# A change to a kernel

A Trainium2 kernel in raw Bass. Each change is traced through the code before it is run; then its result is given, and at the end why.

## The inputs

From the reference program:

~~~python
kernel_name = 'mk_adaln_ffn_d1_seqx_r4_70ee34'
~~~

The reference program's inputs, by name, type and shape:

~~~text
x: float32 [64, 64, 512]
itok_B_0_7: int32 [64]
fside_8xS_0: float32 [8, 64]
L0_cond_weights: float32 [8, 64, 64]
L0_ffn_gate_weight: float32 [16, 512]
L0_ffn_expert_bias: float32 [16]
L0_ffn_gate_proj: float32 [16, 256, 512]
L0_ffn_up_proj: float32 [16, 256, 512]
L0_ffn_down_proj: float32 [16, 512, 256]
L0_ffn_shared_gate: float32 [256, 512]
L0_ffn_shared_up: float32 [256, 512]
L0_ffn_shared_down: float32 [512, 256]
~~~

## The kernel

This version passes the check below. Parts that the changes do not touch are left out, as marked.

~~~python
from contextlib import ExitStack
import concourse.bass as bass
from concourse import mybir
F32 = mybir.dt.float32
F32R = mybir.dt.float32r
I32 = mybir.dt.int32
U32 = mybir.dt.uint32
ALU = mybir.AluOpType
ACT = mybir.ActivationFunctionType
AX = mybir.AxisListType
P = 128
B, C, H = 64, 64, 512
N = B * C
NT = N // P
E, TOPK = 16, 4
NG, GS, TOPG = 4, 4, 2
SCALING = 2.5
I = 256
HK, IK = H // P, I // P
UP = HK * 2 * I
EW = UP + IK * H
BC = 8
NB = NT // BC
SPLITS = 3
NS = 8
# ... lines 26 to 32 stand in the diff
        self.rnd, self.slot = rnd, slot
    def __add__(self, d):
        return Tile(self.rnd + (self.slot + d) // RING, (self.slot + d) % RING)
    def done(self, d=0):
        return self.rnd * RING + (self.slot + d)
def tile_at(n):
# ... lines 39 to 55 stand in the diff
        def ps(name):
            return ctx.enter_context(nc.psum_tensor(name, [P, 512], F32))
        def sem(name):
            return ctx.enter_context(nc.semaphore(name))
        ident = sb("ident", [P, P])
        before = sb("before", [P, P])
        ones = sb("ones", [P, P])
        key16 = sb("key16", [P, E])
        iota_lane = sb("iota_lane", [P, P])
# ... lines 65 to 71 stand in the diff
        subj1h = sb("subj1h", [NS, B])
# ... lines 73 to 76 left out
        raw_w = sb("raw_w", [P, 2 * EW])
        split_w = sb("split_w", [P, SPLITS * 2 * EW], F32R)
        cond_sb = sb("cond_sb", [P, NS * C])
        x_ring = sb("x_ring", [P, RING, H])
        cw_ring = sb("cw_ring", [P, RING, P])
        tok_ring = sb("tok_ring", [P, RING, H + E])
        aT = sb("aT", [P, 2, H])
        xT_hi = sb("xT_hi", [P, 2, H], F32R)
        xT_lo = sb("xT_lo", [P, 2, H], F32R)
# ... lines 86 to 95 stand in the diff
        biased, t0, chosen = passing[0], passing[1], passing[2:]
# ... lines 97 to 114 left out
        n_used = sb("n_used", [P, 1])
# ... lines 116 to 119 left out
        begun = sb("begun", [E, NR])
        running = sb("running", [E, NR])
# ... lines 122 to 139 stand in the diff
        pad_tmp = sb("pad_tmp", [P, NR])
        psT = [ps(f"psT{i}") for i in range(2)]
        psGU = [ps(f"psGU{i}") for i in range(2)]
        psY = [ps(f"psY{i}") for i in range(2)]
        psH = ps("psH")
        psM = ps("psM")
        consts = sem("consts")
        pool_step = sem("pool_step")
# ... lines 148 to 156 stand in the diff
        weights_ready = sem("weights_ready")
# ... lines 158 to 162 left out
        bias_ready = sem("bias_ready")
# ... lines 164 to 170 stand in the diff
        scored = sem("scored")
# ... lines 172 to 174 left out
        order_ready = sem("order_ready")
# ... lines 176 to 179 left out
        table_done = sem("table_done")
# ... lines 181 to 191 stand in the diff
        silu_ready = sem("silu_ready")
        hid_ready = sem("hid_ready")
        hid_xposed = sem("hid_xposed")
        hidT_ready = sem("hidT_ready")
        down_done = sem("down_done")
        y_ready = sem("y_ready")
# ... lines 198 to 211 stand in the diff
        @block.sync
        def _(sp):
            sp.dma_start(itok_row[:], itok.unsqueeze(0)).then_inc(small_loaded, 16)
            sp.dma_start(itok8[:], itok.partition_broadcast(NS)).then_inc(small_loaded, 16)
            for half in range(2):
                sp.dma_start(fside2[:, half * C:(half + 1) * C], fside).then_inc(small_loaded, 16)
                sp.dma_start(cond_sb[half * C:(half + 1) * C, :].rearrange("c (n d) -> c n d", d=C),
                             cond_w.rearrange("n c d -> c n d")).then_inc(small_loaded, 16)
            sp.dma_start(gate_sb[:], gate_w).then_inc(small_loaded, 16)
            sp.dma_start(ebias[:], expert_bias.partition_broadcast(P)).then_inc(small_loaded, 16)
            def load_x(t, n):
                if n is None or n >= RING:
                    sp.wait_ge(cond_done, t.done(1 - RING))
# ... lines 225 to 231 stand in the diff
                    sp.dma_start(raw_w[:, 0:EW], ffn_w[E]).then_inc(shared_loaded, 16)
                sp.wait_ge(h_ready, t.done(1))
                sp.dma_start(rows(t, h_rows), tok_ring[:, t.slot, 0:H]).then_inc(h_stored[t.slot], 16)
            run_tiles(sp, 0, RING, NT // RING - 2, RING, cond_step)
            for s in range(RING):
                sp.wait_ge(h_stored[s], 16 * (NT // RING))
            def load_h(t):
                sp.dma_start(tok_ring[:, t.slot, 0:H], rows(t, h_rows)).then_inc(h_loaded[t.slot], 16)
            def load_residual(t):
                sp.dma_start(x_ring[:, t.slot, :], rows(t, x_rows)).then_inc(x_loaded[t.slot], 16)
            sp.wait_ge(cond_done, NT)
            for n in range(RING):
                load_residual(tile_at(n))
            sp.wait_ge(a_xposed, NT)
            for n in range(RING - 1):
# ... lines 247 to 287 stand in the diff
            def link(ins):
                count[0] += 1
                ins.then_inc(pool_step, 1)
                pool.wait_ge(pool_step, count[0])
# ... lines 292 to 295 left out
            link(pool.affine_select(out=ident[:], in_=ident[:], compare_op=ALU.not_equal, fill=1.0,
                                    base=0, pattern=[[-1, P]], channel_multiplier=1))
            link(pool.affine_select(out=before[:], in_=ones[:], compare_op=ALU.is_gt, fill=0.0,
                                    base=0, pattern=[[1, P]], channel_multiplier=-1))
            def iota(t, step, base, per_partition):
                link(pool.iota(t[:], [[step, t.shape[1]]], base=base, channel_multiplier=per_partition,
                               allow_small_or_imprecise_dtypes=True))
            iota(key16, -1, E, 0)
            iota(iota_lane, 1, 0, 0)
# ... lines 305 to 317 stand in the diff
                    if half == 0 and (n is None or n >= RING):
                        pool.wait_ge(cond_done, t.done(1 - RING))
                        pool.sem_inc(pool_clear, 1)
                    a, b = half * C, half * C + C
                    pool.tensor_copy(cw_ring[a:b, t.slot, a:b],
# ... lines 323 to 332 stand in the diff
            pool.dma_start(h_rows[0:N, H:H + E].rearrange("(c p) e -> p c e", p=P), weights_te[:]
                           ).then_inc(weights_stored, 16)
            split_low(1, 1, 1)
            split_low(0, 2, 2)
# ... lines 337 to 401 stand in the diff
                        act.wait_ge(h_stored[t.slot], t.rnd * 16)
                        act.wait_ge(a_xposed, t.done(1 - RING))
                    act.activation(tok_ring[:, t.slot, 0:H], psY[t.slot % 2][:], ACT.Identity,
                                   bias=bias_tok[:, bass.ds(t.done(), 1)]).then_inc(h_ready, 1)
# ... lines 406 to 416 left out
            def copy_xT(t, n):
                act.wait_ge(xposed, t.done(1))
                if n is None or n >= 2:
                    act.wait_ge(gu_done, t.done(-1))
                act.activation(xT_hi[:, t.slot % 2, :], psT[t.slot % 2][:], ACT.Copy).then_inc(xhi_ready, 1)
            def copy_hidT(t, n):
                act.wait_ge(hid_xposed, t.done(1))
# ... lines 424 to 470 stand in the diff
            act.wait_ge(expert_tab, 1)
            ffn(ROUTED, LAST, True)
        @block.tensor
        def _(pe):
# ... lines 475 to 482 left out
            def transposes(dst, src, parts):
# ... lines 484 to 490 stand in the diff
                    if n is None or n >= 2:
                        pe.wait_ge(h_ready, t.done(-1))
                    pe.matmul(psY[t.slot % 2][:], cw_ring[:, t.slot, :], x_ring[:, t.slot, :],
                              start=True, stop=True).then_inc(cond_done, 1)
                if n is None or 1 <= n <= NT:
# ... lines 496 to 499 left out
                    transposes(psT[u.slot % 2], tok_ring[:, u.slot, 0:H], HK).then_inc(a_xposed, 1)
# ... lines 501 to 508 left out
            run_tiles(pe, *COND, cond_step)
            pe.wait_ge(scored, NT)
            pe.wait_ge(mask_ready, NB)
# ... lines 512 to 522 stand in the diff
                else:
                    pe.wait_ge(h_loaded[t.slot], (t.rnd + 1) * 16)
                if n is None or n >= 2:
                    pe.wait_ge(xT_ready, t.done(-1))
                transposes(psT[t.slot % 2], tok_ring[:, t.slot, 0:H], HK).then_inc(xposed, 1)
            def xpose_hid(t, n):
                pe.wait_ge(hid_ready, t.done(1))
                if n is None or n >= 1:
                    pe.wait_ge(hidT_ready, t.done())
                transposes(psH, hid[:, t.slot % 2, :], IK).then_inc(hid_xposed, 1)
            def weights(t, routed):
                if not routed:
                    return lambda col: split_w[:, col:col + H]
                at = pe.value_load(woff[0:1, bass.ds(t.done(-NT), 1)], min_val=0, max_val=(SPLITS - 1) * 2 * EW)
                return lambda col: split_w[:, bass.ds(at + col, H)]
            def split_product(dst, high, low, slot, parts, w, col):
                for k in range(parts):
                    c = slice(k * P, (k + 1) * P)
                    for a, at in ((high, 0), (high, EW), (low, 0)):
                        mm = pe.matmul(dst, a[:, slot, c], w(at + col + k * H), start=(k == 0 and a is high and at == 0),
                                       stop=(k == parts - 1 and a is low))
# ... lines 544 to 551 stand in the diff
                split_product(psGU[t.slot % 2][:], xT_hi, xT_lo, t.slot % 2, HK, w, 0).then_inc(gu_done, 1)
            def down(t, n, w):
                pe.wait_ge(hidT_ready, t.done(1))
                if n is None or n >= 2:
                    pe.wait_ge(y_ready, t.done(-1))
                split_product(psY[t.slot % 2][:], hidT_hi, hidT_lo, t.slot % 2, IK, w, UP).then_inc(down_done, 1)
            def fill_slots(t, n):
                pe.wait_ge(entry_ready, t.done(1))
                for k in range(TOPK):
                    mm = pe.matmul(psM[:, 0:NRP], lane1h[:, t.slot % 2, k, :], entry[:, t.slot % 2, k, :],
                                   start=(n == 0 and k == 0), stop=(n == NT - 1 and k == TOPK - 1),
                                   skip_group_check=True)
# ... lines 564 to 592 stand in the diff
        @block.vector
        def _(v):
            count, before_loop = [0], [0]
            def link(ins):
                count[0] += 1
                ins.then_inc(dve, 1)
                v.wait_ge(dve, before_loop[0] + count[0])
            def tt(o, a, b, op):
                link(v.tensor_tensor(o, a, b, op))
# ... lines 602 to 614 left out
            def pick(onehot, values, n, keys, again):
                val, one, tmp = per_chunk(values, n), per_chunk(onehot, n), per_chunk(t1[:, 0:BC * n], n)
# ... lines 617 to 670 left out
            src, dst = t0, t1
            d = 1
            while d < NT:
                v.tensor_copy(dst[:, 0:d * E], src[:, 0:d * E])
                tt(dst[:, d * E:], src[:, d * E:], src[:, 0:(NT - d) * E], ALU.add)
                src, dst = dst, src
# ... lines 677 to 728 left out
            v.wait_ge(turns_summed, 1)
# ... lines 730 to 762 stand in the diff
                v.tensor_tensor(xT_lo[:, t.slot % 2, :], psT[t.slot % 2][:], xT_hi[:, t.slot % 2, :].bitcast(F32),
                                ALU.subtract).then_inc(xT_ready, 1)
            def split_hid(t):
                v.wait_ge(hidhi_ready, t.done(1))
                v.tensor_tensor(hidT_lo[:, t.slot % 2, :], psH[:, 0:I], hidT_hi[:, t.slot % 2, :].bitcast(F32),
                                ALU.subtract).then_inc(hidT_ready, 1)
            def mix(t, n, expert):
                v.wait_ge(silu_ready, t.done(1))
                if n is None or n >= 2:
                    v.wait_ge(hid_xposed, t.done(-1))
                half = t.slot % 2
                gate, up = silu[:, half, :], psGU[half][:, I:2 * I]
                if expert is None:
                    ins = v.tensor_tensor(hid[:, half, :], gate, up, ALU.mult)
                else:
                    ins = v.scalar_tensor_tensor(out=hid[:, half, :], in0=gate,
# ... lines 779 to 800 stand in the diff
                    v.wait_ge(table_done, t.done(-1))
                half = t.slot % 2
                lanes = slot_lane[:, bass.ds(c, 1), :].rearrange("p o k -> p (o k)")
                v.tensor_tensor(lane1h[:, half], iota_lane[:].unsqueeze(1).to_broadcast([P, TOPK, P]),
                                lanes.unsqueeze(2).to_broadcast([P, TOPK, P]), ALU.is_equal)
                for k in range(TOPK):
                    ins = v.tensor_scalar(entry[:, half, k, :], iota_tile[:],
# ... lines 808 to 852 stand in the diff
def kernel(x, itok_B_0_7, fside_8xS_0, L0_cond_weights, L0_ffn_gate_weight, L0_ffn_expert_bias,
# ... lines 854 to 863 left out
    down = np.concatenate([L0_ffn_down_proj, np.asarray(L0_ffn_shared_down)[None]])
# ... lines 865 to 874 left out
    }
# ... lines 876 to 882 stand in the diff
~~~

## The check

Each version is built for the chip and then run in the instruction-level simulator with its race detector on. The run must end, and the outputs must be finite and agree with the reference within bounds. A version can fail by a data race, a semaphore race, a deadlock, NaN or inf, wrong values, a read of memory that it has not written, or a refusal by the build. The simulator fills memory that was never written with NaN and refuses most reads of bytes that still belong to an earlier tile. The race detector takes semaphore waits and drains, with what follows from them, as order. Queue order serves between TensorE's matmuls and transposes, except in the row-tile case below; on another engine it does not order a compute instruction's write after an earlier compute instruction's read, whatever the distance. It also counts as data races, when nothing orders them, two engines on one PSUM bank and 32-partition quadrant, reads included; two matmuls from different row tiles of one tiling mode into one bank and quadrant; and two Pool instructions in which different Q7 cores both read or both write the same 16 partitions, the cores being counted from each operand's start partition. A wait on an engine's compute instruction covers its earlier compute instructions. Most reads of SBUF or PSUM bytes last written under another tensor's name are refused, padding included.

## Change 1, to the kernel above

~~~diff
--- before.py
+++ after.py
@@ -26,7 +26,12 @@
 NR = (N * TOPK + E * (P - 1)) // P
 NRP = NR + NR % 2
 RING = 8
-AHEAD = 6
+YRING = 4
+AHEAD = 9
+PADS = 2 * P
+PIECES = 3
+PW = EW // PIECES
+SP_LEAD = 3
 BIG = 3.0e38
 class Tile:
     def __init__(self, rnd, slot):
@@ -39,17 +44,18 @@
     return Tile(n // RING, n % RING)
 def run_tiles(eng, first, head, rounds, tail, step):
     for n in range(first, first + head):
-        step(tile_at(n), n)
+        step(tile_at(n), n, n - first)
     start = first + head
     unroll = 2 if rounds % 2 == 0 else 1
     with eng.Fori(0, rounds // unroll) as turn:
         for j in range(unroll * RING):
-            step(Tile(turn * unroll + (start + j) // RING, (start + j) % RING), None)
-    for n in range(start + RING * rounds, start + RING * rounds + tail):
-        step(tile_at(n), n)
+            step(Tile(turn * unroll + (start + j) // RING, (start + j) % RING), None, j)
+    start += RING * rounds
+    for n in range(start, start + tail):
+        step(tile_at(n), n, n - start)
 def build(nc, x, itok, fside, cond_w, gate_w, expert_bias, ffn_w, out):
     x_rows = x.rearrange("b c t -> (b c) t")
-    h_rows = nc.dram_tensor("h_rows", [N + P, H + E], F32).ap()
+    h_rows = nc.dram_tensor("h_rows", [N + PADS, H + E], F32).ap()
     with ExitStack() as ctx:
         def sb(name, shape, dt=F32):
             return ctx.enter_context(nc.sbuf_tensor(name, shape, dt))
@@ -65,7 +71,7 @@
         iota_tile = sb("iota_tile", [P, NRP])
         iota_full = sb("iota_full", [P, NT])
         token1 = sb("token1", [P, NT])
-        pad_row = sb("pad_row", [P, 1])
+        pad_rows = sb("pad_rows", [P, NRP])
         part_no = sb("part_no", [P, 1])
         itok_row = sb("itok_row", [1, B], I32)
         itok8 = sb("itok8", [NS, B], I32)
@@ -86,10 +92,8 @@
         silu, hid = aT[:, :, 0:I], aT[:, :, I:2 * I]
         hidT_hi = sb("hidT_hi", [P, 2, I], F32R)
         hidT_lo = sb("hidT_lo", [P, 2, I], F32R)
-        y_ring = sb("y_ring", [P, RING, H])
+        y_ring = sb("y_ring", [P, YRING, H])
         zeros = y_ring[:].rearrange("p r h -> p (r h)")[:, 0:H + E]
-        gidx_s = [sb(f"gidx{s}", [P, 1], U32) for s in range(RING)]
-        sidx_s = [sb(f"sidx{s}", [P, 1], U32) for s in range(RING)]
         scores = sb("scores", [P, NT * E])
         passing = [raw_w[:, EW + k * NT * E:EW + (k + 1) * NT * E] for k in range(TOPK + 2)]
         assert (TOPK + 2) * NT * E <= EW
@@ -122,18 +126,21 @@
         takes = sb("takes", [E, E + SPLITS + 1])
         n_tiles = sb("n_tiles", [1, 1])
         turn_f = sb("turn_f", [1, NR + 1])
+        first_f = sb("first_f", [1, NR])
         prep_f = sb("prep_f", [1, NR])
         prep_t = sb("prep_t", [1, NR])
+        raw_t = sb("raw_t", [1, NR])
         order = sb("order", [1, E + SPLITS + 1], I32)
         eid = sb("eid", [1, NR], I32)
-        turn_i = sb("turn_i", [1, NR], I32)
+        turn_i = sb("turn_i", [1, NR + PIECES - 1], I32)
         woff = sb("woff", [1, NR], I32)
         need = sb("need", [1, NR], I32)
-        live = sb("live", [1, E + 1], I32)
-        prep_odd = sb("prep_odd", [1, NR], I32)
-        prep_third = sb("prep_third", [1, NR], I32)
-        opens = sb("opens", [1, NR], I32)
-        prep = sb("prep", [1, NR], I32)
+        first4 = sb("first4", [1, NR], I32)
+        raw_prev = sb("raw_prev", [1, NR + SP_LEAD], I32)
+        prep_odd = sb("prep_odd", [1, NR + PIECES - 1], I32)
+        prep_third = sb("prep_third", [1, NR + PIECES - 1], I32)
+        prep = sb("prep", [1, NR + PIECES - 1], I32)
+        prep_any = sb("prep_any", [1, NR], I32)
         lane1h = sb("lane1h", [P, 2, TOPK, P], F32R)
         entry = sb("entry", [P, 2, TOPK, NRP], F32R)
         idx_all = sb("idx_all", [P, NR], U32)
@@ -148,9 +155,8 @@
         small_loaded = sem("small_loaded")
         raw_loaded = sem("raw_loaded")
         shared_loaded = sem("shared_loaded")
-        high_ready = sem("high_ready")
-        low_a_done = sem("low_a_done")
-        low_b_done = sem("low_b_done")
+        high_ready = [sem(f"high_ready{j}") for j in range(PIECES)]
+        low_done = [sem(f"low_done{j}") for j in range(PIECES)]
         x_loaded = [sem(f"x_loaded{s}") for s in range(RING)]
         x_in = [sem(f"x_in{s}") for s in range(RING)]
         cond_w_ready = sem("cond_w_ready")
@@ -164,7 +170,6 @@
         cond_done = sem("cond_done")
         h_ready = sem("h_ready")
         h_stored = [sem(f"h_stored{s}") for s in range(RING)]
-        pads_stored = sem("pads_stored")
         a_xposed = sem("a_xposed")
         a_xT_ready = sem("a_xT_ready")
         logits_done = sem("logits_done")
@@ -181,11 +186,13 @@
         slots_ready = sem("slots_ready")
         h_loaded = [sem(f"h_loaded{s}") for s in range(RING)]
         gathered = [sem(f"gathered{s}") for s in range(RING)]
-        out_stored = [sem(f"out_stored{s}") for s in range(RING)]
-        scattered = [sem(f"scattered{s}") for s in range(RING)]
-        idx_copied = sem("idx_copied")
+        out_stored = [sem(f"out_stored{s}") for s in range(YRING)]
+        scattered = [sem(f"scattered{s}") for s in range(YRING)]
+        scatter_ok = sem("scatter_ok")
         pool_clear = sem("pool_clear")
         sp_clear = sem("sp_clear")
+        act_clear = sem("act_clear")
+        dve_clear = sem("dve_clear")
         xposed = sem("xposed")
         xT_ready = sem("xT_ready")
         gu_done = sem("gu_done")
@@ -198,14 +205,16 @@
         SMALL = 8 * 16
         COND = (0, RING, NT // RING - 1, 2)
         SHARED = (0, RING, NT // RING - 2, RING)
-        TURNS = (NR - AHEAD - RING) // RING
-        ROUTED = (NT, NR - AHEAD - RING * TURNS, TURNS, AHEAD)
+        TURNS = (NR - RING) // RING // 2 * 2
+        ROUTED = (NT, NR - RING * TURNS - 1, TURNS, 1)
         LAST = NT + NR - 1
         FIRST_LOADS = [0, 2, NT - RING]
-        assert FIRST_LOADS[2] >= NT - SHARED[3] and (E - len(FIRST_LOADS)) % 2
+        assert FIRST_LOADS[2] >= NT - SHARED[3]
         def split_slot(odd, third, start=0, size=EW):
             return (raw_w[:, bass.ds(odd * EW + start, size)], split_w[:, bass.ds(third * (2 * EW) + start, size)],
                     split_w[:, bass.ds(third * (2 * EW) + (EW + start), size)])
+        def y_round(t):
+            return t.rnd * (RING // YRING) + t.slot // YRING
         def rows(t, ap):
             return ap[bass.ds(t.done() * P, P), 0:H]
         block = ctx.enter_context(nc.Block())
@@ -225,7 +234,7 @@
                 sp.dma_start(x_ring[:, t.slot, :], rows(t, x_rows)).then_inc(x_in[t.slot], 16)
             for n in range(RING):
                 load_x(tile_at(n), n)
-            def cond_step(t, n):
+            def cond_step(t, n, j):
                 if n is None or n + RING < NT:
                     load_x(t + RING, None if n is None else n + RING)
                 elif n + RING == NT:
@@ -247,41 +256,51 @@
                 load_h(tile_at(n))
             def load_raw(turn, odd):
                 expert = sp.value_load(order[0:1, bass.ds(turn, 1)], min_val=0, max_val=E - 1)
-                sp.dma_start(raw_w[:, odd * EW:(odd + 1) * EW],
+                sp.dma_start(raw_w[:, bass.ds(odd * EW, EW)],
                              ffn_w[bass.ds(expert, 1), :, :].rearrange("o p w -> (o p) w")
                              ).then_inc(raw_loaded, 16)
             sp.wait_ge(order_ready, 1)
-            def shared_step(t, n):
+            def shared_step(t, n, j):
                 if n in FIRST_LOADS:
                     turn = 1 + FIRST_LOADS.index(n)
                     if turn > 1:
                         sp.wait_ge(raw_loaded, 16 * (turn - 1))
-                        sp.wait_ge(low_a_done, turn - 1)
-                        sp.wait_ge(low_b_done, turn - 1)
+                        for j in range(PIECES):
+                            sp.wait_ge(low_done[j], turn - 1)
                     load_raw(turn, turn % 2)
                 if n is None or n + RING - 1 < NT:
                     if n is None or n > 0:
                         sp.wait_ge(xposed, t.done())
                     load_h(t + (RING - 1))
                 sp.wait_ge(y_ready, t.done(1))
-                sp.dma_start(rows(t, out), y_ring[:, t.slot, :]).then_inc(out_stored[t.slot], 16)
+                sp.dma_start(rows(t, out), y_ring[:, t.slot % YRING, :]).then_inc(out_stored[t.slot % YRING], 16)
                 if n is None or n + RING < NT:
                     load_residual(t + RING)
             run_tiles(sp, *SHARED, shared_step)
             sp.wait_ge(expert_tab, 1)
-            def turn_step(turn, odd):
-                with sp.If(sp.value_load(live[0:1, bass.ds(turn, 1)], min_val=0, max_val=1)):
-                    sp.wait_ge(raw_loaded, (turn + -1) * 16)
+            def next_raw(r):
+                last_turn = sp.value_load(raw_prev[0:1, bass.ds(r, 1)], min_val=0, max_val=E - 1)
+                with sp.If(last_turn):
+                    sp.wait_ge(raw_loaded, last_turn * 16)
                     sp.sem_inc(sp_clear, 1)
-                    sp.wait_ge(low_a_done, turn + -1)
+                    for k in range(PIECES):
+                        sp.wait_ge(low_done[k], last_turn)
+                        sp.sem_inc(sp_clear, 1)
+                    load_raw(last_turn + 1, (last_turn + 1) & 1)
+            for r in range(SP_LEAD):
+                next_raw(r)
+            def routed_step(t, n, j):
+                r = t.done(-NT)
+                next_raw(r + SP_LEAD)
+                before4 = sp.value_load(first4[0:1, bass.ds(r, 1)], min_val=4 * YRING, max_val=4 * (YRING + NR))
+                sp.wait_ge(y_ready, t.done(1))
+                sp.sem_inc(sp_clear, 1)
+                for d in range(1, YRING):
+                    s = (t.slot - d) % YRING
+                    sp.wait_ge(scattered[s], ((before4 + 4 * (YRING - 1 - s)) >> 4) * 16)
                     sp.sem_inc(sp_clear, 1)
-                    sp.wait_ge(low_b_done, turn + -1)
-                    sp.sem_inc(sp_clear, 1)
-                    load_raw(turn, odd)
-            with sp.Fori(0, (E - len(FIRST_LOADS)) // 2) as pair:
-                for j in range(2):
-                    turn_step(pair * 2 + (len(FIRST_LOADS) + 1 + j), j)
-            turn_step(E, 0)
+                sp.sem_inc(scatter_ok, 1)
+            run_tiles(sp, *ROUTED, routed_step)
         @block.gpsimd
         def _(pool):
             count = [0]
@@ -305,13 +324,16 @@
             iota(iota_tile, 1, 0, 0)
             iota(iota_full, P, 0, 0)
             iota(token1, P, 1, 1)
-            iota(pad_row, 0, N + 1, 1)
+            link(pool.iota(pad_rows[:], [[0, NRP // 2], [P, 2]], base=N + 1, channel_multiplier=1,
+                           allow_small_or_imprecise_dtypes=True))
             iota(part_no, 0, 0, 1)
             pool.sem_inc(consts, 1)
-            pool.dma_start(h_rows[N:N + P, :], zeros).then_inc(pads_stored, 16)
-            pool.dma_start(out[N:N + P, :], zeros[:, 0:H]).then_inc(pads_stored, 16)
+            for k in range(PADS // P):
+                pads = slice(N + k * P, N + (k + 1) * P)
+                pool.dma_start(h_rows[pads, :], zeros).then_inc(scattered[2 * k], 16)
+                pool.dma_start(out[pads, :], zeros[:, 0:H]).then_inc(scattered[2 * k + 1], 16)
             pool.wait_ge(small_loaded, SMALL)
-            def cond_step(t, n):
+            def cond_step(t, n, j):
                 for half in range(2):
                     subject = pool.value_load(itok_row[0:1, bass.ds(t.done() * 2 + half, 1)],
                                               min_val=0, max_val=NS - 1)
@@ -323,10 +345,10 @@
                                      cond_sb[a:b, bass.ds(subject * C, C)]).then_inc(cond_w_ready, 1)
             run_tiles(pool, COND[0], COND[1], COND[2], 0, cond_step)
             def split_low(odd, third, turn):
-                pool.wait_ge(high_ready, turn * 2 + 2)
-                for start, size, done in ((0, UP, low_a_done), (UP, EW - UP, low_b_done)):
-                    raw, high, low = split_slot(odd, third, start, size)
-                    pool.tensor_tensor(low, raw, high.bitcast(F32), ALU.subtract).then_inc(done, 1)
+                for j in range(PIECES):
+                    raw, high, low = split_slot(odd, third, j * PW, PW)
+                    pool.wait_ge(high_ready[j], turn + 1)
+                    pool.tensor_tensor(low, raw, high.bitcast(F32), ALU.subtract).then_inc(low_done[j], 1)
             pool.wait_ge(cond_w_ready, 2 * NT)
             split_low(0, 0, 0)
             pool.wait_ge(weights_ready, NB)
@@ -337,65 +359,37 @@
             pool.wait_ge(weights_stored, 16)
             pool.wait_ge(expert_tab, 1)
             pool.wait_ge(slots_ready, 1)
-            pool.wait_ge(pads_stored, 32)
+            for s in range(YRING):
+                pool.wait_ge(scattered[s], 16)
             for s in range(RING):
                 pool.wait_ge(h_stored[s], 16 * (NT // RING))
-            def copy_idx(dst, t, nth):
-                pool.tensor_copy(dst[:], idx_all[:, bass.ds(t.done(-NT), 1)]).then_inc(idx_copied, 1)
-                pool.wait_ge(idx_copied, nth)
-            def gather(t, nth):
-                copy_idx(gidx_s[t.slot], t, nth)
-                pool.sem_inc(pool_clear, 1)
-                pool.indirect_dma_start(tok_ring[:, t.slot, :], None, h_rows[:, :],
-                                        bass.IndirectOffsetOnAxis(gidx_s[t.slot][:], 0)
-                                        ).then_inc(gathered[t.slot], 16)
-            def scatter(t, n, nth):
-                copy_idx(sidx_s[t.slot], t, nth)
-                pool.wait_ge(y_ready, t.done(1))
-                pool.sem_inc(pool_clear, 1)
-                if n != NT:
-                    with pool.If(pool.value_load(opens[0:1, bass.ds(t.done(-NT), 1)], min_val=0, max_val=1)):
-                        for s in range(RING):
-                            if n is None or n >= NT + RING or s < t.slot:
-                                pool.wait_ge(scattered[s], (t.rnd - NT // RING + (1 if s < t.slot else 0)) * 16)
-                        pool.sem_inc(pool_clear, 1)
-                pool.indirect_dma_start(out[:, :], bass.IndirectOffsetOnAxis(sidx_s[t.slot][:], 0),
-                                        y_ring[:, t.slot, :], None, compute_op=ALU.add
-                                        ).then_inc(scattered[t.slot], 16)
-            pool.wait_ge(xposed, NT)
-            for n in range(AHEAD):
-                gather(tile_at(NT + n), n + 1)
-            for s in range(RING):
-                pool.wait_ge(out_stored[s], 16 * (NT // RING))
-            def routed_step(t, n):
-                r = t.done(-NT)
-                if n is None or n + AHEAD <= LAST:
-                    if n != NT:
-                        pool.wait_ge(hid_ready, t.done(AHEAD - RING + 1))
-                    gather(t + AHEAD, r * 2 + AHEAD + (1 if n == NT else 0))
-                    nth = r * 2 + AHEAD + 1
-                else:
-                    nth = NR + r
-                if n != NT:
-                    scatter(t + -1, None if n is None else n - 1, nth)
-                    next_weights(r + -1)
-            def next_weights(r):
-                turn = pool.value_load(prep[0:1, bass.ds(r, 1)], min_val=0, max_val=E)
-                with pool.If(turn):
-                    odd = pool.value_load(prep_odd[0:1, bass.ds(r, 1)], min_val=0, max_val=1)
-                    third = pool.value_load(prep_third[0:1, bass.ds(r, 1)], min_val=0, max_val=SPLITS - 1)
-                    raw, high, low = split_slot(odd, third, 0, UP)
-                    pool.wait_ge(high_ready, turn * 2 + 2)
-                    pool.sem_inc(pool_clear, 1)
-                    pool.tensor_tensor(low, raw, high.bitcast(F32), ALU.subtract).then_inc(low_a_done, 1)
-            run_tiles(pool, *ROUTED, routed_step)
-            scatter(tile_at(LAST), LAST, 2 * NR)
-            for s in range(RING):
-                pool.wait_ge(scattered[s], 16 * ((NR + RING - 1 - s) // RING))
+            def gather(r):
+                pool.indirect_dma_start(tok_ring[:, r % RING, :], None, h_rows[:, :],
+                                        bass.IndirectOffsetOnAxis(idx_all[:, r:r + 1], 0)
+                                        ).then_inc(gathered[r % RING], 16)
+            def scatter(r):
+                pool.indirect_dma_start(out[:, :], bass.IndirectOffsetOnAxis(idx_all[:, r:r + 1], 0),
+                                        y_ring[:, r % YRING, :], None, compute_op=ALU.add
+                                        ).then_inc(scattered[r % YRING], 16)
+            pool.wait_ge(hid_ready, NT)
+            for r in range(RING):
+                gather(r)
+            pool.wait_ge(hid_ready, NT + 1)
+            gather(RING)
+            for s in range(YRING):
+                pool.wait_ge(out_stored[s], 16 * (NT // YRING))
+            for r in range(NR):
+                if r + AHEAD < NR:
+                    pool.wait_ge(hid_ready, NT + r + AHEAD - RING + 1)
+                    gather(r + AHEAD)
+                pool.wait_ge(scatter_ok, r + 1)
+                scatter(r)
+            for s in range(YRING):
+                pool.wait_ge(scattered[s], 16 * ((NR + YRING - 1 - s) // YRING + 1))
         @block.scalar
         def _(act):
             act.wait_ge(bias_ready, 2)
-            def cond_step(t, n):
+            def cond_step(t, n, j):
                 if n is None or n < NT:
                     act.wait_ge(cond_done, t.done(1))
                     if n is None or n >= RING:
@@ -424,47 +418,62 @@
                 if n is None or n >= 2:
                     act.wait_ge(down_done, t.done(-1))
                 act.activation(hidT_hi[:, t.slot % 2, :], psH[:, 0:I], ACT.Copy).then_inc(hidhi_ready, 1)
+            def copy_y(t, n):
+                act.wait_ge(down_done, t.done(1))
+                if n is not None and n < NT + YRING:
+                    act.wait_ge(out_stored[t.slot % YRING], 16 * (NT // YRING))
+                act.wait_ge(scattered[t.slot % YRING], (y_round(t) - (NT // YRING - 1)) * 16)
+                act.activation(y_ring[:, t.slot % YRING, :], psY[t.slot % 2][:], ACT.Copy).then_inc(y_ready, 1)
             def split_high(odd, third):
-                raw, high, low = split_slot(odd, third)
-                act.activation(high, raw, ACT.Copy).then_inc(high_ready, 2)
-            def next_weights(t, first_part):
-                turn = act.value_load(prep[0:1, bass.ds(t.done(-NT), 1)], min_val=0, max_val=E)
+                for j in range(PIECES):
+                    raw, high, low = split_slot(odd, third, j * PW, PW)
+                    act.activation(high, raw, ACT.Copy).then_inc(high_ready[j], 1)
+            def high_piece(t, j):
+                r = t.done(-NT - j)
+                turn = act.value_load(prep[0:1, bass.ds(r + (PIECES - 1), 1)], min_val=0, max_val=E)
                 with act.If(turn):
-                    odd = act.value_load(prep_odd[0:1, bass.ds(t.done(-NT), 1)], min_val=0, max_val=1)
-                    third = act.value_load(prep_third[0:1, bass.ds(t.done(-NT), 1)], min_val=0, max_val=SPLITS - 1)
-                    raw, high, low = split_slot(odd, third, 0 if first_part else UP,
-                                                UP if first_part else EW - UP)
-                    if first_part:
-                        act.wait_ge(raw_loaded, turn * 16)
-                        act.wait_ge(gu_done, t.done())
-                    else:
-                        act.wait_ge(down_done, t.done())
-                    act.activation(high, raw, ACT.Copy).then_inc(high_ready, 1)
+                    odd = act.value_load(prep_odd[0:1, bass.ds(r + (PIECES - 1), 1)], min_val=0, max_val=1)
+                    third = act.value_load(prep_third[0:1, bass.ds(r + (PIECES - 1), 1)], min_val=0, max_val=SPLITS - 1)
+                    raw, high, low = split_slot(odd, third, j * PW, PW)
+                    act.wait_ge(raw_loaded, turn * 16)
+                    act.sem_inc(act_clear, 1)
+                    act.activation(high, raw, ACT.Copy).then_inc(high_ready[j], 1)
+            def next_weights(t, n):
+                any_turn = act.value_load(prep_any[0:1, bass.ds(t.done(-NT), 1)], min_val=0, max_val=E)
+                with act.If(any_turn):
+                    act.wait_ge(gu_done, t.done())
+                    act.wait_ge(down_done, t.done(-2))
+                    for j in range(PIECES - 1, -1, -1):
+                        high_piece(t, j)
+                    act.sem_inc(act_clear, 1)
             def ffn(run, last, routed):
                 first = run[0]
-                def step(t, n):
-                    if n != first:
-                        copy_hidT(t + -1, None if n is None else n - 1)
+                def step(t, n, j):
+                    if routed and (n is None or n >= first + 3):
+                        copy_y(t + -3, None if n is None else n - 3)
                     if n is None or n < last:
                         copy_xT(t + 1, None if n is None else n + 1)
-                    if routed and n != first:
-                        next_weights(t + -1, False)
+                    if routed:
+                        next_weights(t, n)
                     act.wait_ge(gu_done, t.done(1))
                     if n is None or n >= 2:
                         act.wait_ge(hid_ready, t.done(-1))
                     act.activation(silu[:, t.slot % 2, :], psGU[t.slot % 2][:, 0:I], ACT.Silu
                                    ).then_inc(silu_ready, 1)
-                    if routed:
-                        next_weights(t, True)
-                    elif n == RING - 1:
+                    if n != first:
+                        copy_hidT(t + -1, None if n is None else n - 1)
+                    if n == RING - 1 and not routed:
                         act.wait_ge(raw_loaded, 16)
                         split_high(1, 1)
-                    elif n == NT - RING:
+                    elif n == NT - RING and not routed:
                         act.wait_ge(raw_loaded, 32)
                         split_high(0, 2)
                 copy_xT(tile_at(first), first)
                 run_tiles(act, *run, step)
                 copy_hidT(tile_at(last), last)
+                if routed:
+                    for n in range(last - 2, last + 1):
+                        copy_y(tile_at(n), n)
             act.wait_ge(shared_loaded, 16)
             split_high(0, 0)
             ffn(SHARED, NT - 1, False)
@@ -484,7 +493,7 @@
                 for k in range(parts):
                     mm = pe.transpose(dst[:, k * P:(k + 1) * P], src[:, k * P:(k + 1) * P], ident[:])
                 return mm
-            def cond_step(t, n):
+            def cond_step(t, n, j):
                 if n is None or n < NT:
                     pe.wait_ge(x_in[t.slot], (t.rnd + 1) * 16)
                     pe.wait_ge(cond_w_ready, t.done(1) * 2)
@@ -512,11 +521,12 @@
             pe.matmul(psH[:], before[:], mask[:], start=True, stop=True)
             pe.matmul(psM[:], ones[:], mask[:], start=True, stop=True).then_inc(prefix_done, 1)
             pe.wait_ge(turns_ready, 1)
-            for lhs, table, at in ((ones, begun, 0), (part_no, running, NR), (part_no, takes, 2 * NR)):
+            for lhs, table, at in ((ones, begun, 0), (part_no, running, NR), (start_col, running, 2 * NR),
+                                   (part_no, takes, 3 * NR)):
                 mm = pe.matmul(psM[0:1, at:at + table.shape[1]], lhs[0:E, 0:1], table[:], start=True, stop=True)
             mm.then_inc(turns_summed, 1)
-            pe.wait_ge(low_a_done, 1)
-            pe.wait_ge(low_b_done, 1)
+            for j in range(PIECES):
+                pe.wait_ge(low_done[j], 1)
             def xpose(t, n, routed):
                 if routed:
                     pe.wait_ge(gathered[t.slot], (t.rnd - (NT // RING - 1)) * 16)
@@ -544,8 +554,8 @@
                 return mm
             def gate_up(t, n, w, needed):
                 if needed is not None:
-                    pe.wait_ge(low_a_done, needed)
-                    pe.wait_ge(low_b_done, needed)
+                    for j in range(PIECES):
+                        pe.wait_ge(low_done[j], needed)
                 pe.wait_ge(xT_ready, t.done(1))
                 if n is None or n >= 2:
                     pe.wait_ge(hid_ready, t.done(-1))
@@ -564,29 +574,30 @@
                 mm.then_inc(table_done, 1)
             def ffn(run, last, routed):
                 first = run[0]
-                def step(t, n):
-                    prev = None if n is None else n - 1
-                    w = weights(t, routed)
+                kept = []
+                def step(t, n, j):
+                    if j == 0:
+                        kept.clear()
+                    kept.append(weights(t, routed))
                     needed = None
                     if routed:
                         needed = pe.value_load(need[0:1, bass.ds(t.done(-NT), 1)], min_val=1, max_val=E + 1)
-                    w_prev = weights(t + -1, routed) if n != first else None
                     if n is None or n < last:
                         xpose(t + 1, None if n is None else n + 1, routed)
+                    gate_up(t, n, kept[-1], needed)
                     if n != first:
-                        xpose_hid(t + -1, prev)
-                    gate_up(t, n, w, needed)
-                    if n != first:
-                        down(t + -1, prev, w_prev)
+                        xpose_hid(t + -1, None if n is None else n - 1)
                         if not routed:
-                            fill_slots(t + -1, prev)
+                            fill_slots(t + -1, None if n is None else n - 1)
+                    if n is None or n >= first + 2:
+                        down(t + -2, None if n is None else n - 2, kept[-3] if j >= 2 else weights(t + -2, routed))
                 xpose(tile_at(first), first, routed)
                 run_tiles(pe, *run, step)
-                w = weights(tile_at(last), routed)
                 xpose_hid(tile_at(last), last)
                 if not routed:
                     fill_slots(tile_at(last), last)
-                down(tile_at(last), last, w)
+                for n in (last - 1, last):
+                    down(tile_at(n), n, weights(tile_at(n), routed))
             ffn(SHARED, NT - 1, False)
             pe.wait_ge(expert_tab, 1)
             ffn(ROUTED, LAST, True)
@@ -730,33 +741,46 @@
             link(v.memset(turn_f[:, 0:1], 0.0))
             link(v.tensor_copy(turn_f[:, 1:NR + 1], psM[0:1, 0:NR]))
             link(v.tensor_copy(eid[:], psM[0:1, NR:2 * NR]))
-            v.tensor_copy(order[:], psM[0:1, 2 * NR:2 * NR + E + SPLITS + 1]).then_inc(order_ready, 1)
+            link(v.tensor_copy(first_f[:], psM[0:1, 2 * NR:3 * NR]))
+            v.tensor_copy(order[:], psM[0:1, 3 * NR:3 * NR + E + SPLITS + 1]).then_inc(order_ready, 1)
             turn_t = turn_f[:, 1:NR + 1]
-            def remainder(o, turn):
-                link(v.tensor_scalar(turn_i[:], turn, 86.0, None, ALU.mult))
-                link(v.tensor_scalar(turn_i[:], turn_i[:], 8, None, ALU.logical_shift_right))
-                link(v.scalar_tensor_tensor(out=o, in0=turn_i[:], scalar=-float(SPLITS), in1=turn,
+            def remainder(o, tmp, turn):
+                link(v.tensor_scalar(tmp, turn, 86.0, None, ALU.mult))
+                link(v.tensor_scalar(tmp, tmp, 8, None, ALU.logical_shift_right))
+                link(v.scalar_tensor_tensor(out=o, in0=tmp, scalar=-float(SPLITS), in1=turn,
                                             op0=ALU.mult, op1=ALU.add))
             def turn_tables(n):
                 if n == 0:
                     link(v.tensor_scalar(need[:], turn_t, 1.0, None, ALU.add))
-                    link(v.tensor_scalar(live[:], iota_tile[0:1, 0:E + 1], n_used[0:1, 0:1], None, ALU.is_le))
+                    link(v.memset(prep[:], 0))
+                    link(v.memset(raw_prev[:], 0))
                 elif n == 1:
-                    remainder(woff[:], turn_t)
+                    remainder(woff[:], turn_i[:, 0:NR], turn_t)
                     link(v.tensor_scalar(woff[:], woff[:], float(2 * EW), None, ALU.mult))
                 elif n == 2:
                     tt(prep_t[:], turn_t, turn_f[:, 0:NR], ALU.not_equal)
-                    link(v.tensor_scalar(prep_f[:], iota_tile[0:1, 0:NR], n_tiles[:, 0:1], None, ALU.is_ge))
-                    tt(opens[:], prep_t[:], prep_f[:], ALU.max)
+                    link(v.tensor_scalar(prep_f[:], turn_t, float(SPLITS), None, ALU.add))
+                    link(v.scalar_tensor_tensor(out=raw_t[:], in0=prep_f[:], scalar=-1.0, in1=prep_t[:],
+                                                op0=ALU.add, op1=ALU.mult))
+                    link(v.tensor_scalar(prep_f[:], prep_f[:], n_used[0:1, 0:1], None, ALU.is_le))
+                    tt(raw_prev[:, 0:NR], raw_t[:], prep_f[:], ALU.mult)
                 elif n == 3:
                     link(v.tensor_scalar(prep_f[:], turn_t, float(SPLITS - 1), None, ALU.add))
                     tt(prep_t[:], prep_t[:], prep_f[:], ALU.mult)
                     link(v.tensor_scalar(prep_f[:], prep_f[:], n_used[0:1, 0:1], None, ALU.is_le))
-                    tt(prep_t[:], prep_t[:], prep_f[:], ALU.mult)
+                    tt(prep[:, PIECES - 1:], prep_t[:], prep_f[:], ALU.mult)
                 elif n == 4:
-                    link(v.tensor_copy(prep[:], prep_t[:]))
-                    remainder(prep_third[:], prep_t[:])
+                    tt(prep_any[:], prep[:, 0:NR], prep[:, 1:NR + 1], ALU.max)
+                    tt(prep_any[:], prep_any[:], prep[:, 2:NR + 2], ALU.max)
+                    remainder(prep_third[:], turn_i[:], prep[:])
                 elif n == 5:
+                    pad_t = prep_f
+                    link(v.tensor_scalar(pad_t[:], iota_tile[0:1, 0:NR], n_tiles[:, 0:1], None, ALU.is_ge))
+                    link(v.scalar_tensor_tensor(out=pad_t[:], in0=iota_tile[0:1, 0:NR], scalar=-1.0, in1=pad_t[:],
+                                                op0=ALU.add, op1=ALU.mult))
+                    tt(first_f[:], first_f[:], pad_t[:], ALU.max)
+                    link(v.tensor_scalar(first4[:], first_f[:], float(YRING), 4.0, ALU.add, ALU.mult))
+                elif n == 6:
                     v.tensor_scalar(prep_odd[:], prep[:], 1, None, ALU.bitwise_and).then_inc(expert_tab, 1)
             def split_x(t):
                 v.wait_ge(xhi_ready, t.done(1))
@@ -779,22 +803,16 @@
                                                  scalar=tok_ring[:, t.slot, bass.ds(expert + H, 1)],
                                                  in1=up, op0=ALU.mult, op1=ALU.mult)
                 ins.then_inc(hid_ready, 1)
-            def finish(t, n, routed):
+            def finish(t, n):
                 v.wait_ge(down_done, t.done(1))
-                if routed:
-                    if n is None or n >= NT + RING:
-                        v.wait_ge(scattered[t.slot], (t.rnd - NT // RING) * 16)
-                    else:
-                        v.wait_ge(out_stored[t.slot], 16 * (NT // RING))
-                    v.tensor_copy(y_ring[:, t.slot, :], psY[t.slot % 2][:]).then_inc(y_ready, 1)
-                else:
-                    if n is None or n >= RING:
-                        v.wait_ge(out_stored[t.slot], t.rnd * 16)
-                    elif n < 2:
-                        v.wait_ge(pads_stored, 32)
-                    v.wait_ge(x_loaded[t.slot], (t.rnd + 1) * 16)
-                    v.tensor_tensor(y_ring[:, t.slot, :], psY[t.slot % 2][:], x_ring[:, t.slot, :],
-                                    ALU.add).then_inc(y_ready, 1)
+                if n is None or n >= YRING:
+                    v.wait_ge(out_stored[t.slot % YRING], y_round(t) * 16)
+                elif n < 2:
+                    for s in range(YRING):
+                        v.wait_ge(scattered[s], 16)
+                v.wait_ge(x_loaded[t.slot], (t.rnd + 1) * 16)
+                v.tensor_tensor(y_ring[:, t.slot % YRING, :], psY[t.slot % 2][:], x_ring[:, t.slot, :],
+                                ALU.add).then_inc(y_ready, 1)
             def make_entries(t, n):
                 c = t.done()
                 if n is None or n >= 2:
@@ -808,45 +826,56 @@
                                           slot_tile[:, bass.ds(c, 1), k:k + 1].rearrange("p o k -> p (o k)"),
                                           token1[:, bass.ds(c, 1)], ALU.is_equal, ALU.mult)
                 ins.then_inc(entry_ready, 1)
-            def next_weights(r):
-                turn = v.value_load(prep[0:1, bass.ds(r, 1)], min_val=0, max_val=E)
+            def low_piece(t, j):
+                r = t.done(-NT - j)
+                turn = v.value_load(prep[0:1, bass.ds(r + (PIECES - 1), 1)], min_val=0, max_val=E)
                 with v.If(turn):
-                    odd = v.value_load(prep_odd[0:1, bass.ds(r, 1)], min_val=0, max_val=1)
-                    third = v.value_load(prep_third[0:1, bass.ds(r, 1)], min_val=0, max_val=SPLITS - 1)
-                    raw, high, low = split_slot(odd, third, UP, EW - UP)
-                    v.wait_ge(high_ready, turn * 2 + 2)
-                    v.wait_ge(low_b_done, turn)
-                    v.tensor_tensor(low, raw, high.bitcast(F32), ALU.subtract).then_inc(low_b_done, 1)
+                    odd = v.value_load(prep_odd[0:1, bass.ds(r + (PIECES - 1), 1)], min_val=0, max_val=1)
+                    third = v.value_load(prep_third[0:1, bass.ds(r + (PIECES - 1), 1)], min_val=0, max_val=SPLITS - 1)
+                    raw, high, low = split_slot(odd, third, j * PW, PW)
+                    v.wait_ge(high_ready[j], turn + 1)
+                    v.sem_inc(dve_clear, 1)
+                    v.wait_ge(low_done[j], turn)
+                    v.sem_inc(dve_clear, 1)
+                    v.tensor_tensor(low, raw, high.bitcast(F32), ALU.subtract).then_inc(low_done[j], 1)
+            def next_weights(t):
+                any_turn = v.value_load(prep_any[0:1, bass.ds(t.done(-NT), 1)], min_val=0, max_val=E)
+                with v.If(any_turn):
+                    for j in range(PIECES - 1, -1, -1):
+                        low_piece(t, j)
+                    v.sem_inc(dve_clear, 1)
             def fill_idx():
                 v.wait_ge(table_done, NT)
-                link(v.tensor_scalar(pad_tmp[:], psM[:, 0:NR], 0.0, pad_row[:, 0:1], ALU.is_equal, ALU.mult))
+                link(v.scalar_tensor_tensor(out=pad_tmp[:], in0=psM[:, 0:NR], scalar=0.0, in1=pad_rows[:, 0:NR],
+                                            op0=ALU.is_equal, op1=ALU.mult))
                 v.scalar_tensor_tensor(out=idx_all[:], in0=psM[:, 0:NR], scalar=-1.0, in1=pad_tmp[:],
                                        op0=ALU.add, op1=ALU.add).then_inc(slots_ready, 1)
             def ffn(run, last, routed):
                 first = run[0]
-                def step(t, n):
+                def step(t, n, j):
                     expert = None
                     if routed:
                         expert = v.value_load(eid[0:1, bass.ds(t.done(-NT), 1)], min_val=0, max_val=E - 1)
-                    if n != first:
-                        split_hid(t + -1)
+                    elif n is None or n >= first + 3:
+                        finish(t + -3, None if n is None else n - 3)
                     if n is None or n < last:
                         split_x(t + 1)
-                    if routed and (n is None or n >= first + 2):
-                        next_weights(t.done(-NT - 2))
-                    mix(t, n, expert)
-                    if n != first:
-                        finish(t + -1, None if n is None else n - 1, routed)
-                    if not routed:
+                    if routed:
+                        next_weights(t)
+                    else:
                         make_entries(t, n)
                         if n is not None and n < first + RING:
                             turn_tables(n - first)
+                    mix(t, n, expert)
+                    if n != first:
+                        split_hid(t + -1)
                 split_x(tile_at(first))
                 run_tiles(v, *run, step)
                 split_hid(tile_at(last))
                 if not routed:
                     fill_idx()
-                finish(tile_at(last), last, routed)
+                    for n in range(last - 2, last + 1):
+                        finish(tile_at(n), n)
             ffn(SHARED, NT - 1, False)
             v.wait_ge(expert_tab, 1)
             ffn(ROUTED, LAST, True)
@@ -876,7 +905,7 @@
     nc = bacc.Bacc("TRN2", target_bir_lowering=False, num_devices=1)
     args = [nc.dram_tensor(n, a.shape, mybir.dt.from_np(a.dtype), kind="ExternalInput").ap()
             for n, a in arrays.items()]
-    out = nc.dram_tensor("out", [N + P, H], F32, kind="ExternalOutput").ap()
+    out = nc.dram_tensor("out", [N + PADS, H], F32, kind="ExternalOutput").ap()
     build(nc, *args, out)
     r = run(nc, [arrays], core_ids=[0])
     return r.results[0]["out"][:N].reshape(B, C, H)
~~~

### Trace

1. The diff in order.
- Constants: YRING=4, AHEAD=9, PADS=256, PIECES=3, PW=1024, SP_LEAD=3.
- `run_tiles` passes a third argument `j`; `h_rows` and `out` grow to N+256 rows.
- `pad_row` becomes `pad_rows [P,NRP]`; `y_ring` shrinks to 4 slots; gidx/sidx go.
- New tables `first_f`, `raw_t`, `first4`, `raw_prev`, `prep_any`; `prep*` gain two leading columns.
- `high_ready`, `low_done` become three semaphores each; `pads_stored` goes, pads count on `scattered`.
- `ROUTED` is reshaped. SP loads raw weights and grants scatters through `scatter_ok`.
- Pool is unrolled, gathers and scatters only. ACT gets `copy_y` and piecewise high splits.
- PE runs `down` two tiles late. psM gains a table. DVE takes all routed low splits; `finish` is shared only.

2. Sizes. NT=32, NR=(16384+2032)//128=143, NRP=144, EW=3072=3*PW. TURNS=(135//8)//2*2=16. ROUTED=(32,14,16,1), and 14+128+1=143 tiles, LAST=174. The loop starts at n=46 with 8 trips of 16 steps. SHARED=(0,8,2,8) is one trip of 16. psM tables end at 3*143+20=449 of 512 columns. SBUF shrinks by 8 KiB in `y_ring`; the additions are small rows.

3. Pads. The four pad DMAs give each `scattered[s]` 16. Their source `zeros` spans y_ring columns 0..527, slots 0 and 1. Does `finish(0)` overwrite it early? `elif n < 2` waits all four at 16. Pool also waits all four before routed work. Closed.

4. Indices. `pad_rows` runs from 4097 to 4097+127+128=4352; after the -1 the maximum is row 4351 of 4352. All gathered pad rows are zeroed, all H+E columns. `psM==0` selects the pad, so real slots keep token1-1.

5. Could two scatters in flight share a row? `first4` is 4(F+4), and the wait is `((4F+16+4(3-s))>>4)*16` = ((F+3-s)//4+1)*16, the pad plus every scatter r<F on slot s. F=5: s=0 wants 3*16 (pad, 0, 4), s=1 wants 2*16. Correct. F is the expert's first tile, or r-1 past `n_tiles`. Tiles of one expert hold distinct tokens and only its last tile has padding. Pad tile r may overlap r-1, whose pad rows have the other parity. The own slot is skipped, but `y_ready` follows `copy_y`, which waits (n//4-7)*16: r=4 needs 32, pad plus scatter 0. Closed. `start_col` is set in omitted lines; its use fits a first-tile column.

6. Y slots. Shared tile 4 waits `out_stored[0]` at 16, tile 28 at 112. `copy_y(32..35)` waits 128. Could ACT's `y_ready` for tile 32 stand in for DVE's tile 31? `copy_y(32)` runs in ACT step 35; step 34 waited `hid_ready>=33`, a DVE instruction behind `finish(31)`. Ordered.

7. Gathers. Slots 0..7 go after `hid_ready>=32`, slot 0 again after 33. Then at r, gather r+9 waits NT+r+2, so tile r+1, user of slot (r+1)%8, is mixed and transposed. The last is r=133, gather 142. Final scatter counts: s=0 has 36 scatters, waits 37*16. Correct. Offsets are static columns of `idx_all`, ready by `slots_ready`.

8. PE step t: xpose(t+1), gate_up(t), xpose_hid(t-1), down(t-2). down(t-2) needs `y_ready>=t-3`, tiles to t-4, copied in ACT step t-1. copy_y(t-3) needs down(t-3), in PE step t-1. copy_hidT(t-1) needs down through t-3, also step t-1. psH is single: xpose_hid(t-1) waits `hidT_ready>=t-1`, split_hid(t-2), in DVE step t-1. `kept[-3]` is used for j>=2; j=0,1 reload t-2. The tail does down(173), down(174). No cycle here.

9. Shared phase. make_entries(t) waits `table_done>=t-1`, fill_slots(t-2), in PE step t-1; it does not need mix(t). finish(t-3) needs down(t-3), which needs split_hid from DVE step t-2. SP at n=2 waits low_done 1, at n=24 waits 2; Pool's turn 1 follows ACT at n=7. ACT at n=24 needs raw 32, issued at SP n=2. Closed.

10. Weight slots. A turn T starting at r' prepares T+2 into the third of T-1, piece j at tile r'+j. Piece 0 and 1 (columns below 2048) need gate_up(r'-1): `gu_done>=t` gives it. Piece 2 at t=r'+2 needs down(r'-1): `down_done>=t-2`=r' covers it. The low writer waits for the high one. Table index r+2-j is at least 0 at r=0, where the memset zeros stand.

11. Can one-tile turns deadlock? gate_up(r'+2) may need piece 2, made in DVE step r'+2 ahead of mix. ACT needs gu through r'+1 and down(r'-1), both earlier on PE. SP at step q can block on low pieces made as late as step q+4. ACT there does copy_y(q+1), needing scatter q-3, already granted. Raw data for that turn was loaded by an earlier `next_raw`. In the prologue, next_raw(2) can need step 3, where the `scattered` wait of copy_y(0) needs only the pads. No cycle.

12. Raw slots. At r=0 `raw_prev`=3: turn 4 goes to slot 0 once raw is 48 and low_done 3, which means turn 2 in slot 0 is consumed. The maximum of `last_turn` is n_used-1, at most 15. `raw_prev[NR:]` is zero. DVE waits `low_done[j]>=turn`, so Pool's turn 2 precedes turn 3.

13. Tables. `raw_t` = (turn+3-1)*changed, `prep` = (turn+2)*changed, both masked by `n_used`. `(x*86)>>8` gives x//3 to 16. n=6 still lies below RING, so `expert_tab` is incremented. psM is read in `first_f` and `order` before make_entries permits fill_slots.

14. PSUM pairs: ACT then DVE on psT, psGU and psH are chained by xhi_ready, silu_ready and hidhi_ready; psY has one reader per phase. The riskiest new access is the overlapping scatter-add, closed by the `first4` waits with the alternating pad rows. The residue is whether register expressions with `>>` and `&` build, and the omitted `start_col`. A pass is forecast.

Verdict before the run: it passes the check (chance of passing: 79 in 100).

### Result

The version passed the check. It also gave the right result on a Trainium2 chip.

## Why change 1 passed

A near version deadlocked:

~~~text
DeadlockException: Deadlock detected!
simulate(): machine quiescent with 5 timeline(s) still parked — deadlock:
  Core 0: SP waits for ACT, ACT waits for SP.
  The program has branches, so an instruction said to be still to come may never run.
  Core 0: SP is stuck at I-2883 (EventSemaphore, just after kernel.py:282): y_ready (Sem196) is 59 and must be >= 60. ACT I-8240 (Activation, kernel.py:421) adds 1 on each pass of its loop, and ACT is stuck in that loop at I-11679; 19 more instructions would add to it.
[cut]
~~~

From that version to this one (the hunks that bear on the fault; 3 others are left out):

~~~diff
--- before.py
+++ after.py
@@ -32,4 +32,5 @@
 PIECES = 3
 PW = EW // PIECES
+SP_LEAD = 3
 BIG = 3.0e38
 class Tile:
@@ -278,6 +279,18 @@
             run_tiles(sp, *SHARED, shared_step)
             sp.wait_ge(expert_tab, 1)
+            def next_raw(r):
+                last_turn = sp.value_load(raw_prev[0:1, bass.ds(r, 1)], min_val=0, max_val=E - 1)
+                with sp.If(last_turn):
+                    sp.wait_ge(raw_loaded, last_turn * 16)
+                    sp.sem_inc(sp_clear, 1)
+                    for k in range(PIECES):
+                        sp.wait_ge(low_done[k], last_turn)
+                        sp.sem_inc(sp_clear, 1)
+                    load_raw(last_turn + 1, (last_turn + 1) & 1)
+            for r in range(SP_LEAD):
+                next_raw(r)
             def routed_step(t, n, j):
                 r = t.done(-NT)
+                next_raw(r + SP_LEAD)
                 before4 = sp.value_load(first4[0:1, bass.ds(r, 1)], min_val=4 * YRING, max_val=4 * (YRING + NR))
                 sp.wait_ge(y_ready, t.done(1))
@@ -288,12 +301,4 @@
                     sp.sem_inc(sp_clear, 1)
                 sp.sem_inc(scatter_ok, 1)
-                last_turn = sp.value_load(raw_prev[0:1, bass.ds(r, 1)], min_val=0, max_val=E - 1)
-                with sp.If(last_turn):
-                    sp.wait_ge(raw_loaded, last_turn * 16)
-                    sp.sem_inc(sp_clear, 1)
-                    for k in range(PIECES):
-                        sp.wait_ge(low_done[k], last_turn)
-                        sp.sem_inc(sp_clear, 1)
-                    load_raw(last_turn + 1, (last_turn + 1) & 1)
             run_tiles(sp, *ROUTED, routed_step)
         @block.gpsimd
~~~

The riskiest spot is the circle between SP and ACT. In step t, ACT runs `copy_y(t + -3, ...)` and only then `next_weights(t, n)`, whose pieces wait `raw_loaded, turn * 16`. The raw data for turn T+2 is issued under the `raw_prev` entry of the tile r'' that opens turn T-1.

The near version issued it after SP's `y_ready` wait for r'', which ACT meets only in step r''+3. ACT first wants the data where turn T opens, at r''+1 if T-1 has one tile. Turns of one or two tiles close the circle.

The message fits. `y_ready` is 59, so ACT has copied tile 58, in step 61 (r=29). SP wants 60, tile 59 (r=27), which ACT copies in step 62. ACT is likely parked in step 61 on `raw_loaded`, for a turn opening at r=29 whose load hangs on the entry of r=27 or 28. The message does not name ACT's semaphore.

`next_raw(r + SP_LEAD)` ahead of the `y_ready` wait keeps it right. Entry r'' is handled once SP has passed tile r''-4, copied in ACT step r''-1, before the data is wanted. Its own `low_done` wait reaches at most step q+4 (q = r''-3), where `copy_y` needs scatter q-3, already granted. The rule, that each wait needs an increment not behind itself, comes from code and message.

The trace in hindsight. The forecast was right. Step 11 decided it, in part: it tested SP blocked on `low_done` (as late as q+4, recounted correct) and noted that raw data was "loaded by an earlier `next_raw`". It did not set SP's `y_ready` wait against ACT's `raw_loaded` wait, the circle that the near version met; step 14 ranked the scatter-add as riskiest instead. Steps 5 and 14 rest on the omitted setup of `start_col`, and step 14 left open whether `>>` and `&` expressions build; the pass settles the build and shows no wrong value from `start_col` on the tested inputs.

To carry over. When one queue both issues prefetches and waits on a delayed output of their consumer, count for the shortest turn which consumer step needs the prefetch and which step releases the issuer. The release must come first.
